# A change to a kernel

A Trainium2 kernel in raw Bass. Each change is traced through the code before it is run; then its result is given, and at the end why.

## The inputs

From the reference program:

~~~python
kernel_name = 'mk_sandwich_d1_jaxref_r4_687e42'
~~~

The reference program's inputs, by name, type and shape:

~~~text
L0_attn_x: float32 [8, 512, 256]
L0_attn_W_in: float32 [1088, 256]
L0_attn_dw_weight: float32 [512, 4]
L0_attn_dw_bias: float32 [512]
L0_attn_W_bc: float32 [4096, 512]
L0_attn_W_out: float32 [256, 512]
L0_attn_skip: float32 [512]
L0_attn_A_log: float32 [32, 32]
L0_attn_dt_bias: float32 [32]
L0_ffn_W1: float32 [1024, 256]
L0_ffn_b1: float32 [1024]
L0_ffn_W2: float32 [256, 1024]
L0_ffn_b2: float32 [256]
~~~

## The kernel

This version passes the check below. Parts that the changes do not touch are left out, as marked.

~~~python
from contextlib import ExitStack
import concourse.bass as bass
from concourse import mybir
F32 = mybir.dt.float32
ALU = mybir.AluOpType
ACT = mybir.ActivationFunctionType
AX = mybir.AxisListType
P = 128
B, T, D = 8, 512, 256
TT = T // P
KD = D // P
DI = 512
KI = DI // P
# ... lines 14 to 18 left out
FF = 1024
KF = FF // P
# ... lines 21 to 29 left out
    def __init__(self, ctx, nc, name, per, step=1, credited=True):
        self.sem, self.per, self.step = ctx.enter_context(nc.semaphore(name)), per, step
        self.given = per if credited else 0
    def at(self, b, item):
        return (b * self.per + self.given + item + 1) * self.step
class Own:
    def __init__(self, sem):
        self.sem, self.n = sem, 0
    def one(self):
        self.n += 1
        return 1
# ... lines 41 to 44 left out
def project(nc, a, dram):
    with ExitStack() as ctx:
        def sb(name, shape):
            return ctx.enter_context(nc.sbuf_tensor(name, shape, F32))
        def sem(name):
            return ctx.enter_context(nc.semaphore(name))
# ... lines 51 to 66 left out
        gate = sb("gate", [P, KI, T])
        svg = sb("svg", [P, KI, T])
# ... lines 69 to 82 left out
        def sig(name, per, step=1, credited=True):
# ... lines 84 to 87 left out
        const_set = sem("p_const_set")
# ... lines 89 to 114 left out
        with nc.Block() as block:
            @block.sync
            def _(sp):
# ... lines 118 to 123 left out
                with sp.Fori(0, B) as b:
# ... lines 125 to 129 left out
                    sp.dma_start(dram["gateT"][b], gate.ap()).then_inc(gate_stored.sem, gate_stored.step)
# ... lines 131 to 141 left out
                    sp.dma_start(dram["svgT"][b], svg.ap()).then_inc(svg_stored.sem, svg_stored.step)
# ... lines 143 to 196 left out
            def _(act):
# ... lines 198 to 200 left out
                act.wait_ge(const_set, 4)
# ... lines 202 to 209 left out
                def body(b, last):
# ... lines 211 to 227 left out
                    for i in range(KI):
                        act.wait_ge(tile_made.sem, tile_made.at(b, KI + i))
                        act.activation(gate[:, i, :], ps_w[(KI + i) % BANKS].ap(), ACT.Silu).then_inc(gate_ready.sem, gate_ready.step)
# ... lines 231 to 245 left out
            def _(dve):
                for s in (var_ready, xn_ready, one_ez_ready, steps_ready, conv_ready, svg_ready):
                    dve.sem_inc(s.sem, s.given * s.step)
                dve.memset(vraw.ap(), 0.0).then_inc(const_set, 1)
                dve.memset(zero.ap(), 0.0).then_inc(const_set, 1)
                dve.memset(E.ap(), 1.0).then_inc(const_set, 1)
                dve.memset(eps.ap(), LN_EPS).then_inc(const_set, 1)
                dve.wait_ge(consts_in, 96)
                dve.wait_ge(const_set, 4)
                own = Own(own_dve)
                def layernorm(b):
# ... lines 257 to 268 left out
                    for t in range(TT):
                        dve.tensor_scalar(xn[:, t, :], x[:, t, :], mv[:, t, 0:1], rstd[:, t:t + 1],
                                          ALU.subtract, ALU.mult).then_inc(xn_ready.sem, xn_ready.step)
                def convolve(b, taps_):
                    for k in taps_:
                        for i in range(KI):
# ... lines 275 to 277 left out
                            if k == 0:
                                dve.tensor_scalar(conv[:, i, :], src, taps[:, i, 0:1], dw_bias[:, i:i + 1],
                                                  ALU.mult, ALU.add).then_inc(own.sem, own.one())
                            else:
                                ins = dve.scalar_tensor_tensor(out=conv[:, i, :], in0=src, scalar=taps[:, i, k:k + 1],
                                                               in1=conv[:, i, :], op0=ALU.mult, op1=ALU.add)
# ... lines 284 to 286 left out
                def one_plus_exp(b):
# ... lines 288 to 290 left out
                    dve.tensor_scalar(w.ap(), ez.ap(), 1.0, None, ALU.add).then_inc(one_ez_ready.sem, one_ez_ready.step)
                def step_sizes(b):
# ... lines 293 to 298 left out
                    dve.tensor_tensor(dt.ap(), dt.ap(), ez.ap(), ALU.mult).then_inc(own.sem, own.one())
                    dve.wait_ge(exps_ready.sem, exps_ready.at(b, 2))
                    dve.tensor_scalar(kd.ap(), ek.ap(), 1.0, 1.0 / K_MAX, ALU.add, ALU.mult).then_inc(own.sem, own.one())
                    dve.wait_ge(own.sem, own.n)
                    dve.tensor_tensor(dt.ap(), dt.ap(), lz.ap(), ALU.mult).then_inc(own.sem, own.one())
# ... lines 304 to 307 left out
                    dve.tensor_tensor(kd.ap(), kd.ap(), dt.ap(), ALU.mult).then_inc(own.sem, own.one())
                    dve.wait_ge(own.sem, own.n)
                    dve.tensor_scalar(kd.ap(), kd.ap(), 1.0, None, ALU.add).then_inc(own.sem, own.one())
                    dve.wait_ge(own.sem, own.n)
                    for c in range(2):
                        dve.tensor_tensor_scan(E[:, c, 1:], halves(kd)[:, c, :], halves(zero)[:, c, :], 1.0,
                                               ALU.mult, ALU.add).then_inc(own.sem, own.one())
                    dve.wait_ge(own.sem, own.n)
                    dve.reciprocal(halves(e_inv), E[:, :, 1:]).then_inc(own.sem, own.one())
                    dve.tensor_tensor(halves(beta), halves(dt), E[:, :, 0:C], ALU.mult).then_inc(own.sem, own.one())
                    dve.wait_ge(own.sem, own.n)
                    dve.scalar_tensor_tensor(out=n_alpha.ap(), in0=dt.ap(), scalar=-1.0, in1=e_inv.ap(),
                                             op0=ALU.mult, op1=ALU.mult).then_inc(own.sem, own.one())
                    dve.tensor_copy(e_last.ap(), halves(e_inv)[:, :, C - 1]).then_inc(own.sem, own.one())
                    dve.wait_ge(own.sem, own.n)
                    dve.tensor_tensor(gd.ap(), n_alpha.ap(), beta.ap(), ALU.mult).then_inc(steps_ready.sem, steps_ready.step)
                def body(b, last):
# ... lines 325 to 333 left out
                    for i in range(KI):
                        dve.wait_ge(val_ready.sem, val_ready.at(b, i))
                        dve.scalar_tensor_tensor(out=svg[:, i, :], in0=val[:, i, :], scalar=skip[:, i:i + 1],
                                                 in1=gate[:, i, :], op0=ALU.mult, op1=ALU.mult).then_inc(svg_ready.sem, svg_ready.step)
# ... lines 338 to 345 left out
def mix(nc, a, dram):
# ... lines 347 to 350 left out
    with ExitStack() as ctx:
        def sb(name, shape):
            return ctx.enter_context(nc.sbuf_tensor("m_" + name, shape, F32))
        def ps(name):
            return ctx.enter_context(nc.psum_tensor("m_ps_" + name, [P, T], F32))
        def sem(name):
            return ctx.enter_context(nc.semaphore("m_" + name))
        def sig(name, per, step=1, credited=True):
# ... lines 359 to 365 left out
        one = sb("one", [P, 1])
# ... lines 367 to 403 left out
        const_set = sem("const_set")
# ... lines 405 to 421 left out
        sums_made = sig("sums_made", HG)
# ... lines 423 to 456 left out
        with nc.Block() as block:
            @block.sync
            def _(sp):
# ... lines 460 to 512 left out
                sp.wait_ge(const_set, 6)
# ... lines 514 to 551 left out
            def _(pe):
                for s in (a_made, *val_used, sums_made, scales_made, g_made, kT_made, dX_made, y_made, even_outputs):
                    pe.sem_inc(s.sem, s.given * s.step)
                pe.wait_ge(consts_in, 80)
                pe.wait_ge(const_set, 6)
# ... lines 557 to 569 left out
                def sum_squares(b, group):
# ... lines 571 to 575 left out
                    mm.then_inc(sums_made.sem, sums_made.step)
# ... lines 577 to 688 left out
            def _(act):
# ... lines 690 to 693 left out
                act.wait_ge(const_set, 6)
# ... lines 695 to 716 left out
                def evacuate(b, group, j, loads=True):
# ... lines 718 to 721 left out
                    act.wait_ge(sums_made.sem, sums_made.at(b, group - 1))
# ... lines 723 to 727 left out
                def norms(b, group):
                    act.wait_ge(sums_made.sem, sums_made.at(b, group))
# ... lines 730 to 816 left out
            def _(dve):
# ... lines 818 to 820 left out
                dve.memset(one.ap(), 1.0).then_inc(const_set, 1)
                dve.memset(scale_rows.ap(), 0.0).then_inc(const_set, 1)
                dve.memset(e_end.ap(), 1.0).then_inc(const_set, 1)
                dve.memset(factor.ap(), 1.0).then_inc(const_set, 1)
                dve.memset(ps_y.ap(), 0.0).then_inc(const_set, 1)
                dve.memset(carry.ap(), 1.0).then_inc(const_set, 1)
                own = Own(own_dve)
                dve.wait_ge(const_set, 6)
# ... lines 829 to 840 left out
                def step_psi(b, half, first, last):
                    for i in range(first, last):
# ... lines 843 to 845 left out
                        if i % 2 == 0:
                            dve.tensor_tensor(prod.ap().rearrange("p r k c -> p r (k c)"),
                                              psi[:, half, t].rearrange("p r k c -> p r (k c)"),
                                              shear[:, half, t].rearrange("p k c -> p (k c)").unsqueeze(1
                                              ).to_broadcast([P, 2, 2 * HALF * NC]), ALU.mult).then_inc(steps.sem, steps.one())
                        else:
                            ins = dve.tensor_tensor(psi[:, half, t + 1], psi[:, half, t],
                                                    prod[:, :, ::-1, :], ALU.add)
                            ins.then_inc(steps.sem, steps.one()) if t < C - 1 else ins.then_inc(stepped.sem, stepped.step)
                def step_rows(b, half, t):
                    before = steps.n
                    for row in range(2):
                        if t:
                            dve.wait_ge(steps.sem, before if row else before - 1)
                        dve.tensor_tensor(prod[:, row], psi[:, half, t, row], shear[:, half, t],
                                          ALU.mult).then_inc(steps.sem, steps.one())
                    for row in range(2):
                        dve.wait_ge(steps.sem, before + 1 + row)
                        ins = dve.tensor_tensor(psi[:, half, t + 1, row], psi[:, half, t, row],
                                                prod[:, row, ::-1, :], ALU.add)
                        ins.then_inc(steps.sem, steps.one()) if row == 0 or t < C - 1 else ins.then_inc(stepped.sem, stepped.step)
                def log_sum(b, group):
                    dve.wait_ge(log_ready.sem, log_ready.at(b, group))
                    dve.tensor_tensor_scan(det[group % 2].ap(), carry.ap().rearrange("p c t -> p (c t)"),
                                           det[group % 2].ap(), 0.0, ALU.mult, ALU.add).then_inc(sum_ready.sem, sum_ready.step)
# ... lines 871 to 877 left out
                def scales(b, group, between):
                    dve.wait_ge(compact_in.sem, compact_in.at(b, (group + 1) * NJ - 1))
                    dve.tensor_scalar(compact.ap(), compact.ap(), NORM_EPS, None, ALU.add).then_inc(own.sem, own.one())
# ... lines 881 to 886 left out
                    dve.tensor_tensor(compact.ap(), compact.ap(), factor.ap(), ALU.mult).then_inc(rows_ready.sem, rows_ready.step)
# ... lines 888 to 895 left out
                def body(b, last):
                    for group in range(HG):
# ... lines 898 to 912 left out
                        dve.tensor_tensor(r4[:, 0:2, :], r4[:, 0:2, :], ps_g[:, 0:2, :], ALU.mult).then_inc(own.sem, own.one())
# ... lines 914 to 916 left out
                        dve.tensor_tensor(r4[:, 2:4, :], r4[:, 2:4, :], ps_g[:, 2:4, :], ALU.mult).then_inc(scaled.sem, scaled.step)
# ... lines 918 to 923 left out
                        dve.tensor_tensor(by_chunk(k.ap()), over_rows_of(r4[:, 0, :]),
                                          psi_g[:, :, 0, :, 0:C], ALU.mult).then_inc(own.sem, own.one())
                        kz_made = own.n
                        advance(1)
                        dve.tensor_tensor(by_chunk(kt.ap()), over_rows_of(r4[:, 1, :]),
                                          psi_g[:, :, 1, :, 1:], ALU.mult).then_inc(own.sem, own.one())
# ... lines 930 to 933 left out
                        dve.tensor_tensor(r4[:, 2:4, :], r4[:, 2:4, :],
                                          det[s].ap().unsqueeze(1).to_broadcast([P, 2, T]), ALU.mult).then_inc(own.sem, own.one())
                        c_scaled = own.n
                        dve.wait_ge(own.sem, kx_made)
                        dve.tensor_tensor(k.ap(), k.ap(), kt.ap(), ALU.add).then_inc(k_ready.sem, k_ready.step)
# ... lines 939 to 941 left out
                        dve.tensor_tensor(by_chunk(kt.ap()), over_rows_of(r4[:, 2, :]),
                                          psi_g[:, :, 1, :, 1:], ALU.mult).then_inc(own.sem, own.one())
                        advance(1)
                        dve.tensor_tensor(by_chunk(q[s].ap())[:, ::-1], over_rows_of(r4[:, 3, :]),
                                          psi_g[:, :, 0, :, 1:], ALU.mult).then_inc(raw_used.sem, raw_used.step)
# ... lines 947 to 955 left out
                        dve.tensor_tensor(end.ap(), det_end.unsqueeze(1).to_broadcast([P, 2, NC]), e_end[:, :, group, :],
                                          ALU.mult).then_inc(own.sem, own.one())
# ... lines 958 to 960 left out
                        dve.tensor_tensor(coef.ap(), psi_g[:, ::-1, ::-1, :, C].rearrange("p r k c -> p k r c"),
                                          end.ap().unsqueeze(2).to_broadcast([P, 2, 2, NC]),
                                          ALU.mult).then_inc(coef_ready.sem, coef_ready.step)
# ... lines 964 to 970 left out
                        for c in range(NC - 1):
                            if c:
                                dve.tensor_tensor(V.ap(), dX[:, c], X[:, c - 1], ALU.add).then_inc(own.sem, own.one())
# ... lines 974 to 977 left out
                            dve.tensor_tensor(cross.ap(), coef[:, :, :, c].unsqueeze(3).to_broadcast([P, 2, 2, DH]),
                                              into.unsqueeze(1).to_broadcast([P, 2, 2, DH]), ALU.mult).then_inc(own.sem, own.one())
# ... lines 980 to 985 left out
                            if c == NC // 2:
                                for two in range(2):
                                    heads = slice(two * 2, two * 2 + 2)
                                    dve.wait_ge(g_made.sem, g_made.at(b, group))
                                    dve.tensor_tensor(g[:, heads, :].rearrange("p h (c t) -> p h c t", c=PAIRS),
                                                      ps_g[:, heads, 0:PAIRS * C].rearrange("p h (c t) -> p h c t", c=PAIRS),
                                                      causal.ap().unsqueeze(1).unsqueeze(1).to_broadcast([P, 2, PAIRS, C]),
                                                      ALU.mult).then_inc(g_ready.sem, g_ready.step)
# ... lines 994 to 1000 left out
def ffn(nc, a, dram, out):
    F32R = mybir.dt.float32r
    with ExitStack() as ctx:
        def sb(name, shape, dt=F32):
            return ctx.enter_context(nc.sbuf_tensor("f_" + name, shape, dt))
        def sem(name):
            return ctx.enter_context(nc.semaphore("f_" + name))
        def sig(name, per, step=1, credited=True):
            return Signal(ctx, nc, "f_" + name, per, step, credited)
        ident = sb("ident", [P, P])
        ones = sb("ones", [P, P])
        w_out = sb("w_out", [P, KI, D])
        w1 = sb("w1", [P, KD, FF])
        w2 = sb("w2", [P, KF, D])
# ... lines 1015 to 1017 left out
        t2 = sb("t2", [P, KF, D], F32R)
        b1 = sb("b1", [P, KF])
        b2 = sb("b2", [P, D])
        eps = sb("eps", [P, 1])
        total = sb("total", [P, 2])
        half = sb("half", [P, 2])
        nhalf = sb("nhalf", [P, 2])
        y = [sb(f"y{s}", [P, KI, T]) for s in range(2)]
        gate = [sb(f"gate{s}", [P, KI, T]) for s in range(2)]
        svg = [sb(f"svg{s}", [P, KI, T]) for s in range(2)]
        x = [sb(f"x{s}", [P, TT, D]) for s in range(2)]
        x1 = [sb(f"x1{s}", [P, TT, D]) for s in range(2)]
        proj = sb("proj", [P, TT, D])
        stats = sb("stats", [P, TT, 6])
        mv = [sb(f"mv{n}", [P, TT, 2]) for n in range(3)]
        sd = [sb(f"sd{n}", [P, TT]) for n in range(3)]
        rstd = [sb(f"rstd{n}", [P, TT]) for n in range(3)]
        on = sb("on", [P, TT, D])
        xn = sb("xn", [P, TT, D])
        xh = sb("xh", [P, KD, T], F32R)
        xl = sb("xl", [P, KD, T], F32R)
        g = sb("g", [P, KF, T])
        gh = sb("gh", [P, KF, T], F32R)
        gl = sb("gl", [P, KF, T], F32R)
        o2 = sb("o2", [P, TT, D])
        res = sb("res", [P, TT, D])
        ps_o = [ctx.enter_context(nc.psum_tensor(f"f_ps_o{k}", [P, 2, D], F32)) for k in range(2)]
        ps_x = [ctx.enter_context(nc.psum_tensor(f"f_ps_x{k}", [P, T], F32)) for k in range(KD)]
        ps_h = [ctx.enter_context(nc.psum_tensor(f"f_ps_h{k}", [P, T], F32)) for k in range(2)]
        ps_2 = [ctx.enter_context(nc.psum_tensor(f"f_ps_2{k}", [P, 2, D], F32)) for k in range(2)]
        consts_in = sem("consts_in")
        weights_in = sem("weights_in")
        const_set = sem("const_set")
        sums_made = sem("sums_made")
        ternary_ready = sem("ternary_ready")
        x_in = [sig(f"x_in{s}", 1, 16) for s in range(2)]
        y_in = [sig(f"y_in{s}", 3, 16) for s in range(2)]
        gated = sig("gated", 1)
        proj_made = sig("proj_made", 1)
        proj_ready = sig("proj_ready", 2)
        proj_used = sig("proj_used", 1)
        x1_ready = sig("x1_ready", 1)
        var_ready = sig("var_ready", 2)
        sd_ready = sig("sd_ready", 2)
        var2_ready = sig("var2_ready", 1)
        sd2_ready = sig("sd2_ready", 1)
        xn_ready = sig("xn_ready", 1)
        xT_made = sig("xT_made", 1)
        xh_ready = sig("xh_ready", KD)
        xl_ready = sig("xl_ready", KD)
        h_made = sig("h_made", KF)
        g_ready = sig("g_ready", KF)
        gh_ready = sig("gh_ready", KF)
        gl_ready = sig("gl_ready", KF)
        o2_made = sig("o2_made", 1)
        o2_ready = sig("o2_ready", 1)
        res_ready = sig("res_ready", 1)
        res_stored = sig("res_stored", 1, 16)
        own_dve, own_pool = sem("own_dve"), sem("own_pool")
        def rows(eng, body):
            for s in range(2):
                body(s, s, 0, 3)
            with eng.Fori(1, B // 2 - 1) as i:
                for s in range(2):
                    body(i * 2 + s, s, i, 3)
            for s in range(2):
                body(B - 2 + s, s, B // 2 - 1, 1 - s)
        with nc.Block() as block:
            @block.sync
            def _(sp):
                for dst, src in ((ident, a["ident"]), (b1, a["b1"])):
                    sp.dma_start(dst.ap(), src).then_inc(consts_in, 16)
                sp.dma_start(b2.ap(), a["b2"].to_broadcast([P, D])).then_inc(consts_in, 16)
                for s in (*x_in, *y_in):
                    sp.sem_inc(s.sem, s.given * s.step)
                def load_gates(b, s):
                    for dst, name in ((gate, "gateT"), (svg, "svgT")):
                        sp.dma_start(dst[s].ap(), dram[name][b]).then_inc(y_in[s].sem, y_in[s].step)
                def load_y(b, s):
                    src = dram["yT"][b].rearrange("g c t -> (g c) t").rearrange("(k p) t -> p k t", p=P)
# ... lines 1098 to 1109 stand in the diff
                    for s in range(2):
                        sp.wait_ge(gated.sem, gated.at(i * 2 + s, 0))
                        load_gates(i * 2 + s + 2, s)
                        sp.wait_ge(proj_made.sem, proj_made.at(i * 2 + s, 0))
                        load_y(i * 2 + s + 2, s)
                        sp.wait_ge(x1_ready.sem, x1_ready.at(i * 2 + s, 0))
                        load_x(i * 2 + s + 2, s)
            @block.gpsimd
            def _(pool):
# ... lines 1119 to 1125 stand in the diff
                    pool.wait_ge(own.sem, own.n)
                    pool.sem_clear(own.sem)
                    own.n = 0
                rows(pool, body)
            @block.tensor
            def _(pe):
                for s in (proj_made, xT_made, h_made, o2_made):
                    pe.sem_inc(s.sem, s.given * s.step)
                pe.wait_ge(consts_in, 64)
                def project_out(b, s, t):
                    if t == 0:
                        pe.wait_ge(gated.sem, gated.at(b, 0))
                        pe.wait_ge(proj_ready.sem, proj_ready.at(b, -1))
                    for k in range(KI):
                        mm = pe.matmul(ps_o[t // 2][:, t % 2, :], y[s][:, k, t * P:(t + 1) * P], w_out[:, k, :],
                                       start=(k == 0), stop=(k == KI - 1), skip_group_check=True)
                    if t == TT - 1:
                        mm.then_inc(proj_made.sem, proj_made.step)
                def transpose_xn(b):
                    pe.wait_ge(xn_ready.sem, xn_ready.at(b, 0))
                    pe.wait_ge(xl_ready.sem, xl_ready.at(b, -1))
                    for k in range(KD):
                        for t in range(TT):
                            mm = pe.transpose(ps_x[k][:, t * P:(t + 1) * P], xn[:, t, k * P:(k + 1) * P], ident.ap())
                    mm.then_inc(xT_made.sem, xT_made.step)
                for t in range(TT):
                    project_out(0, 0, t)
                    if t == 0:
                        pe.wait_ge(const_set, 4)
                        pe.matmul(ps_h[0][:, 0:2], ones.ap(), total.ap(), start=True, stop=True).then_inc(sums_made, 1)
                for t in range(TT):
                    project_out(1, 1, t)
                transpose_xn(0)
                pe.wait_ge(ternary_ready, 2)
                def body(b, s, i, left):
                    pe.wait_ge(xl_ready.sem, xl_ready.at(b, KD - 1))
                    for f in range(KF):
                        pe.wait_ge(g_ready.sem, g_ready.at(b, f - 2))
                        for k in range(KD):
                            for part in (xh, xl):
                                mm = pe.matmul(ps_h[f % 2].ap(), t1[:, k, f * P:(f + 1) * P], part[:, k, :],
                                               start=(k == 0 and part is xh), stop=(k == KD - 1 and part is xl))
                        mm.then_inc(h_made.sem, h_made.step)
                    if left > 1:
                        for t in range(TT):
                            project_out(b + 2, s, t)
                    if left:
                        transpose_xn(b + 1)
                    pe.wait_ge(gl_ready.sem, gl_ready.at(b, KF - 1))
                    pe.wait_ge(o2_ready.sem, o2_ready.at(b, -1))
                    for t in range(TT):
                        for f in range(KF):
                            for part in (gh, gl):
                                mm = pe.matmul(ps_2[t // 2][:, t % 2, :], part[:, f, t * P:(t + 1) * P], t2[:, f, :],
                                               start=(f == 0 and part is gh), stop=(f == KF - 1 and part is gl),
                                               skip_group_check=True)
                    mm.then_inc(o2_made.sem, o2_made.step)
                rows(pe, body)
            @block.scalar
            def _(act):
                for s in (sd_ready, sd2_ready, proj_ready, xh_ready, g_ready, gh_ready, res_stored):
                    act.sem_inc(s.sem, s.given * s.step)
                act.wait_ge(consts_in, 64)
                act.wait_ge(const_set, 4)
                def deviation(b, n):
                    act.wait_ge(var_ready.sem, var_ready.at(b, n))
                    act.activation(sd[n].ap(), mv[n][:, :, 1], ACT.Sqrt, bias=eps.ap()).then_inc(sd_ready.sem, sd_ready.step)
                def copy_projection(b):
                    act.wait_ge(proj_made.sem, proj_made.at(b, 0))
                    act.wait_ge(proj_used.sem, proj_used.at(b, -1))
                    for n in range(2):
                        act.activation(proj[:, 2 * n:2 * n + 2, :], ps_o[n].ap(), ACT.Copy).then_inc(proj_ready.sem, proj_ready.step)
                def high_part(b):
                    act.wait_ge(xT_made.sem, xT_made.at(b, 0))
                    act.wait_ge(h_made.sem, h_made.at(b, -1))
                    for k in range(KD):
                        act.activation(xh[:, k, :], ps_x[k].ap(), ACT.Copy).then_inc(xh_ready.sem, xh_ready.step)
                def store(b):
                    act.wait_ge(res_ready.sem, res_ready.at(b, 0))
                    act.dma_start(out[b].rearrange("(t p) d -> p t d", p=P), res.ap()).then_inc(res_stored.sem, res_stored.step)
                copy_projection(0)
                deviation(0, 0)
                deviation(0, 1)
                copy_projection(1)
                high_part(0)
                deviation(1, 0)
                def body(b, s, i, left):
                    act.wait_ge(o2_made.sem, o2_made.at(b, -1))
                    for f in range(KF):
                        act.wait_ge(h_made.sem, h_made.at(b, f))
                        act.wait_ge(gl_ready.sem, gl_ready.at(b - 1, f))
                        act.activation(g[:, f, :], ps_h[f % 2].ap(), ACT.Gelu, bias=b1[:, f:f + 1]).then_inc(g_ready.sem, g_ready.step)
                        act.wait_ge(g_ready.sem, g_ready.at(b, f))
                        act.activation(gh[:, f, :], g[:, f, :], ACT.Copy).then_inc(gh_ready.sem, gh_ready.step)
                    if not (isinstance(b, int) and b == 0):
                        store(b - 1)
                    if left:
                        deviation(b + 1, 1)
                    if left > 1:
                        copy_projection(b + 2)
                    if left:
                        high_part(b + 1)
                    if left > 1:
                        deviation(b + 2, 0)
                    act.wait_ge(var2_ready.sem, var2_ready.at(b, 0))
                    act.activation(sd[2].ap(), mv[2][:, :, 1], ACT.Sqrt, bias=eps.ap()).then_inc(sd2_ready.sem, sd2_ready.step)
                rows(act, body)
                store(B - 1)
                act.wait_ge(res_stored.sem, res_stored.at(B - 1, 0))
            @block.vector
            def _(dve):
                for s in (var_ready, var2_ready, proj_used, x1_ready, xn_ready, xl_ready, gl_ready, o2_ready, res_ready):
                    dve.sem_inc(s.sem, s.given * s.step)
                own = Own(own_dve)
                dve.memset(ones.ap(), 1.0).then_inc(const_set, 1)
                dve.memset(eps.ap(), LN_EPS).then_inc(const_set, 1)
                def moments(src, n, signal):
                    for t in range(TT):
                        dve.bn_stats(stats[:, t, :], src(t)).then_inc(own.sem, own.one())
                    dve.wait_ge(own.sem, own.n)
                    for t in range(TT):
                        ins = dve.bn_aggr(mv[n][:, t, :], stats[:, t, :])
                        ins.then_inc(own.sem, own.one()) if t < TT - 1 else ins.then_inc(signal.sem, signal.step)
                def normalise(dst, src, n, count=None):
                    for t in range(TT):
                        ins = dve.tensor_scalar(dst[:, t, :], src(t), mv[n][:, t, 0:1], rstd[n][:, t:t + 1],
                                                ALU.subtract, ALU.mult)
                        ins.then_inc(own.sem, own.one()) if count is None or t < TT - 1 else ins.then_inc(count.sem, count.step)
                def projection_moments(b):
                    dve.wait_ge(proj_ready.sem, proj_ready.at(b, 1))
                    moments(lambda t: proj[:, t, :], 0, var_ready)
                def first_residual(b, s, i):
                    dve.wait_ge(sd_ready.sem, sd_ready.at(b, 0))
                    dve.reciprocal(rstd[0].ap(), sd[0].ap()).then_inc(own.sem, own.one())
                    dve.wait_ge(own.sem, own.n)
                    normalise(on, lambda t: proj[:, t, :], 0, proj_used)
                    dve.wait_ge(own.sem, own.n)
                    dve.wait_ge(proj_used.sem, proj_used.at(b, 0))
                    dve.wait_ge(x_in[s].sem, x_in[s].at(i, 0))
                    dve.tensor_tensor(x1[s].ap(), x[s].ap(), on.ap(), ALU.add).then_inc(x1_ready.sem, x1_ready.step)
                    dve.wait_ge(x1_ready.sem, x1_ready.at(b, 0))
                    moments(lambda t: x1[s][:, t, :], 1, var_ready)
                def second_norm(b, s):
                    dve.wait_ge(sd_ready.sem, sd_ready.at(b, 1))
                    dve.reciprocal(rstd[1].ap(), sd[1].ap()).then_inc(own.sem, own.one())
                    dve.wait_ge(own.sem, own.n)
                    dve.wait_ge(xT_made.sem, xT_made.at(b, -1))
                    normalise(xn, lambda t: x1[s][:, t, :], 1, xn_ready)
                def low_part(b):
                    dve.wait_ge(h_made.sem, h_made.at(b, -1))
                    for k in range(KD):
                        dve.wait_ge(xh_ready.sem, xh_ready.at(b, k))
                        dve.tensor_tensor(xl[:, k, :], ps_x[k].ap(), xh[:, k, :].bitcast(F32), ALU.subtract).then_inc(xl_ready.sem, xl_ready.step)
                dve.wait_ge(weights_in, 32)
                flat = [w.ap().rearrange("p k o -> p (k o)") for w in (w1, w2)]
                for n in range(2):
                    dve.tensor_reduce(total[:, n:n + 1], flat[n], AX.X, ALU.add,
                                      apply_absolute_value=True).then_inc(const_set, 1)
                dve.wait_ge(sums_made, 1)
                dve.tensor_scalar(half.ap(), ps_h[0][:, 0:2], 1.0 / (D * FF), NORM_EPS, ALU.mult, ALU.max).then_inc(own.sem, own.one())
                dve.wait_ge(own.sem, own.n)
                dve.tensor_scalar(nhalf.ap(), half.ap(), -0.5, None, ALU.mult).then_inc(own.sem, own.one())
                dve.wait_ge(own.sem, own.n)
                dve.tensor_scalar(half.ap(), half.ap(), 0.5, None, ALU.mult).then_inc(own.sem, own.one())
                dve.wait_ge(own.sem, own.n)
                for n, (w, tern) in enumerate(((flat[0], t1), (flat[1], t2))):
                    dve.tensor_scalar(above.ap(), w, half[:, n:n + 1], None, ALU.is_gt).then_inc(own.sem, own.one())
                    dve.tensor_scalar(below.ap(), w, nhalf[:, n:n + 1], None, ALU.is_lt).then_inc(own.sem, own.one())
                    dve.wait_ge(own.sem, own.n)
# ... lines 1295 to 1300 stand in the diff
                projection_moments(1)
                low_part(0)
                dve.wait_ge(own.sem, own.n)
                dve.sem_clear(own.sem)
                own.n = 0
                def body(b, s, i, left):
                    dve.wait_ge(o2_made.sem, o2_made.at(b, -1))
                    for f in range(KF):
                        dve.wait_ge(gh_ready.sem, gh_ready.at(b, f))
                        dve.tensor_tensor(gl[:, f, :], g[:, f, :], gh[:, f, :].bitcast(F32), ALU.subtract).then_inc(gl_ready.sem, gl_ready.step)
                        if left and f == KF // 2 - 1:
                            first_residual(b + 1, 1 - s, i + s)
                    if left:
                        second_norm(b + 1, 1 - s)
                    if left > 1:
                        projection_moments(b + 2)
                    if left:
                        low_part(b + 1)
                    dve.wait_ge(o2_made.sem, o2_made.at(b, 0))
                    for half_ in range(2):
                        ins = dve.tensor_tensor(o2[:, 2 * half_:2 * half_ + 2, :], ps_2[half_].ap(),
                                                b2.ap().unsqueeze(1).to_broadcast([P, 2, D]), ALU.add)
                        ins.then_inc(o2_ready.sem, o2_ready.step) if half_ else ins.then_inc(own.sem, own.one())
                    dve.wait_ge(own.sem, own.n)
                    dve.wait_ge(o2_ready.sem, o2_ready.at(b, 0))
                    moments(lambda t: o2[:, t, :], 2, var2_ready)
                    dve.wait_ge(sd2_ready.sem, sd2_ready.at(b, 0))
                    dve.reciprocal(rstd[2].ap(), sd[2].ap()).then_inc(own.sem, own.one())
                    dve.wait_ge(own.sem, own.n)
                    normalise(o2, lambda t: o2[:, t, :], 2)
                    dve.wait_ge(own.sem, own.n)
                    dve.wait_ge(res_stored.sem, res_stored.at(b, -1))
                    dve.tensor_tensor(res.ap(), x1[s].ap(), o2.ap(), ALU.add).then_inc(res_ready.sem, res_ready.step)
                    dve.wait_ge(own.sem, own.n)
                    dve.sem_clear(own.sem)
                    own.n = 0
                rows(dve, body)
def build(nc, a, out):
    def scratch(name, *shape):
        return nc.dram_tensor("scratch_" + name, shape, F32, kind="Internal").ap()
    dram = {
        "shear": scratch("shear", B, 2, H, T), "beta": scratch("beta", B, H, T), "dt": scratch("dt", B, H, T),
        "e_inv": scratch("e_inv", B, H, T), "gd": scratch("gd", B, H, T), "e_end": scratch("e_end", B, H, NC),
        "valT": scratch("valT", B, P, KI, T), "gateT": scratch("gateT", B, P, KI, T),
        "svgT": scratch("svgT", B, P, KI, T), "u": scratch("u", B, P, HG, TT, HP * DH),
        "norm": scratch("norm", 2, NJ * HP, T), "yT": scratch("yT", B, HG, HP * DH, T),
    }
    project(nc, a, dram)
    mix(nc, a, dram)
    ffn(nc, a, dram, out)
_OUTS = [((B, T, D), "float32")]
def kernel(L0_attn_x, L0_attn_W_in, L0_attn_dw_weight, L0_attn_dw_bias, L0_attn_W_bc, L0_attn_W_out, L0_attn_skip,
           L0_attn_A_log, L0_attn_dt_bias, L0_ffn_W1, L0_ffn_b1, L0_ffn_W2, L0_ffn_b2):
    import numpy as np
    import concourse.bacc as _bacc
    from concourse.bass_utils import run_bass_kernel_spmd as _run
    def tiles(v):
        v = np.asarray(v)
        return v.reshape(-1, P, *v.shape[1:]).swapaxes(0, 1)
    w_in = np.asarray(L0_attn_W_in)
    steps = w_in[2 * DI:].reshape(H, 2, D)
    w_bc = np.asarray(L0_attn_W_bc).reshape(HG, HP, NJ, N, KI, P)
    p = np.arange(P)
    arrays = {
        "x": L0_attn_x,
        "w_inT": np.concatenate([w_in[:2 * DI], steps[:, 0], steps[:, 1]]).T,
        "taps": tiles(L0_attn_dw_weight), "dw_bias": tiles(L0_attn_dw_bias), "skip": tiles(L0_attn_skip),
        "dt_bias": np.repeat(np.asarray(L0_attn_dt_bias), TT).reshape(P, 1),
        "w_bcT": w_bc.transpose(0, 2, 5, 4, 1, 3).reshape(HG, NJ, P, KI * P),
        "a_log": np.asarray(L0_attn_A_log).reshape(HG, P).T,
        "w_outT": np.asarray(L0_attn_W_out).T,
        "w1T": np.asarray(L0_ffn_W1).T, "b1": tiles(L0_ffn_b1),
        "w2T": np.asarray(L0_ffn_W2).T, "b2": np.asarray(L0_ffn_b2).reshape(1, D),
        "ident": np.eye(P, dtype=np.float32),
        "head_sum": (p[:, None] // N == np.arange(N)[None]).astype(np.float32),
        "causal": (p[:, None] <= p[None]).astype(np.float32),
        "head_block": np.repeat((p[:, None] // N == np.arange(HP)[None]).astype(np.float32), DH, axis=1),
    }
    arrays = {k: np.ascontiguousarray(v) for k, v in arrays.items()}
    nc = _bacc.Bacc("TRN2", target_bir_lowering=False, num_devices=1)
# ... lines 1381 to 1386 left out
~~~

## The check

Each version is built for the chip and then run in the instruction-level simulator with its race detector on. The run must end, and the outputs must be finite and agree with the reference within bounds. A version can fail by a data race, a semaphore race, a deadlock, NaN or inf, wrong values, a read of memory that it has not written, or a refusal by the build. The simulator fills memory that was never written with NaN and refuses most reads of bytes that still belong to an earlier tile. The race detector takes semaphore waits and drains, with what follows from them, as order. Queue order serves between TensorE's matmuls and transposes, except in the row-tile case below; on another engine it does not order a compute instruction's write after an earlier compute instruction's read, whatever the distance. It also counts as data races, when nothing orders them, two engines on one PSUM bank and 32-partition quadrant, reads included; two matmuls from different row tiles of one tiling mode into one bank and quadrant; and two Pool instructions in which different Q7 cores both read or both write the same 16 partitions, the cores being counted from each operand's start partition. A wait on an engine's compute instruction covers its earlier compute instructions. Most reads of SBUF or PSUM bytes last written under another tensor's name are refused, padding included.

## Change 1, to the kernel above

~~~diff
--- before.py
+++ after.py
@@ -1098,12 +1098,12 @@
                     sp.dma_start(y[s].ap(), src).then_inc(y_in[s].sem, y_in[s].step)
                 def load_x(b, s):
                     sp.dma_start(x[s].ap(), a["x"][b].rearrange("(t p) d -> p t d", p=P)).then_inc(x_in[s].sem, x_in[s].step)
+                sp.dma_start(w1.ap(), a["w1T"].rearrange("(k p) o -> p k o", p=P)).then_inc(weights_in, 16)
+                sp.dma_start(w2.ap(), a["w2T"].rearrange("(k p) o -> p k o", p=P)).then_inc(weights_in, 16)
                 for s in range(2):
                     load_y(s, s)
                     load_gates(s, s)
                     if s == 0:
-                        sp.dma_start(w1.ap(), a["w1T"].rearrange("(k p) o -> p k o", p=P)).then_inc(weights_in, 16)
-                        sp.dma_start(w2.ap(), a["w2T"].rearrange("(k p) o -> p k o", p=P)).then_inc(weights_in, 16)
                         sp.dma_start(w_out.ap(), a["w_outT"].rearrange("(k p) o -> p k o", p=P)).then_inc(consts_in, 16)
                     load_x(s, s)
                 with sp.Fori(0, B // 2 - 1) as i:
@@ -1119,7 +1119,11 @@
                 pool.sem_inc(gated.sem, gated.given * gated.step)
                 own = Own(own_pool)
                 def body(b, s, i, left):
+                    if isinstance(b, int) and b == 0:
+                        return
                     pool.wait_ge(y_in[s].sem, y_in[s].at(i, 2))
+                    if isinstance(b, int) and b == 1:
+                        pool.wait_ge(gated.sem, gated.at(0, 0))
                     pool.tensor_tensor(y[s].ap(), y[s].ap(), gate[s].ap(), ALU.mult).then_inc(own.sem, own.one())
                     pool.wait_ge(own.sem, own.n)
                     pool.tensor_tensor(y[s].ap(), y[s].ap(), svg[s].ap(), ALU.add).then_inc(gated.sem, gated.step)
@@ -1295,6 +1299,10 @@
                     dve.tensor_tensor(tern.ap().rearrange("p k o -> p (k o)"), above.ap(), below.ap(),
                                       ALU.subtract).then_inc(ternary_ready, 1)
                     dve.wait_ge(ternary_ready, n + 1)
+                dve.wait_ge(y_in[0].sem, y_in[0].at(0, 2))
+                dve.tensor_tensor(y[0].ap(), y[0].ap(), gate[0].ap(), ALU.mult).then_inc(own.sem, own.one())
+                dve.wait_ge(own.sem, own.n)
+                dve.tensor_tensor(y[0].ap(), y[0].ap(), svg[0].ap(), ALU.add).then_inc(gated.sem, gated.step)
                 projection_moments(0)
                 first_residual(0, 0, 0)
                 second_norm(0, 0)
~~~

### Trace

1. Hunks, in order.
- Hunk 1 (SP): the `w1` and `w2` loads (`weights_in`, +16 each) move ahead of the `for s in range(2)` loop. `w_out` (`consts_in`) stays inside `if s == 0`.
- Hunk 2 (Pool): `body` returns at once for b = 0. For b = 1 it adds `pool.wait_ge(gated.sem, gated.at(0, 0))`. It touches `y_in`, `gated` and `own_pool`.
- Hunk 3 (DVE): the gating of batch 0 is added after the ternary loop. It waits on `y_in[0]`, computes `y[0]*gate[0]` (+1 on `own_dve`) and then `y[0]+svg[0]` (+1 on `gated`).

2. Hunk 1. Does any count change? `weights_in` still gets 2×16 = 32, matching `dve.wait_ge(weights_in, 32)`. `consts_in` gets `ident`, `b1`, `b2` and `w_out`, 64 in total, matching the waits for 64. Each wait is for the full total, so issue order is irrelevant. This hunk is closed.

3. Semaphore values. `at(b, item) = (b*per + given + item + 1)*step`.
- `gated`: per 1, given 1, so the credit is 1. `at(0,0)` = 2 and `at(1,0)` = 3.
- `y_in[0]`: per 3, step 16, credit 48. `at(0,2)` = (0+3+2+1)×16 = 96, which is the credit plus three DMAs. The DVE wait therefore covers `y[0]`, `gate[0]` and `svg[0]`. The reloads of slot 0 sit behind `gated.at(0,0)` = 2.

4. Pool. For b = 0 the return skips the `y_in[0]` wait, both ops and the `own` clear. `own.n` stays 0 and `own_pool` stays 0. For b = 1 Pool waits for `y_in[1]` ≥ 96, then `gated` ≥ 2, which needs the credit plus the DVE increment. In the `Fori` trips b is `i * 2 + s`, not an int. In the tail, b = 6 and 7 are ints that match neither test. So the value 2 on `gated` can come only from DVE's new add, because every Pool increment after the credit stands behind the b = 1 wait.

5. When does DVE reach that add? The DVE program order before it is:
- `dve.wait_ge(weights_in, 32)`, met by SP with no dependence on `gated`;
- two memsets and two `tensor_reduce`, bringing `const_set` to 4;
- `dve.wait_ge(sums_made, 1)`;
- the `half`/`nhalf` ops and the ternary loop;
- the new gating, which increments `gated`.

The increment of `gated` therefore comes after `sums_made` ≥ 1.

6. Who increments `sums_made`? In `ffn` it is `sem("sums_made")`, a plain semaphore with no credit. It is not in PE's credit list `(proj_made, xT_made, h_made, o2_made)`. The only increment is in the PE prologue:
`for t in range(TT): project_out(0, 0, t)`, then `if t == 0:` `pe.wait_ge(const_set, 4)` and `pe.matmul(ps_h[0][:, 0:2], ...).then_inc(sums_made, 1)`.
That matmul follows `project_out(0, 0, 0)`, whose first line for t = 0 is `pe.wait_ge(gated.sem, gated.at(b, 0))`, a wait for 2.

7. Can the matmul get past that wait? The Trainium skill, "PSUM — Partial Sum Buffer", states that matmuls start and complete in program order and that the Vector queue is strict FIFO. The `sums_made` matmul cannot start before the four `project_out` matmuls, and those stand behind `gated` ≥ 2. The DVE add cannot start before the wait on `sums_made`.

8. The state by hand:
- `gated` = 1 (credit only).
- PE waits for `gated` ≥ 2.
- DVE waits for `sums_made` ≥ 1, with the value at 0.
- Pool waits for `gated` ≥ 2.
- SP, on trip i = 0, waits for `gated.at(0,0)` = 2.
- ACT in `copy_projection(0)` waits for `proj_made.at(0,0)` = 2, with only the credit of 1 given.

PE waits on DVE and DVE waits on PE. Before the change Pool supplied the increment needing only `y_in[0]`, so no cycle existed. The cycle now holds on every schedule.

9. Remaining places.
- The new DVE operands are fp32 SBUF tensors of shape [128, 4, 512], all starting at partition 0, so both inputs start in one quadrant and are legal.
- The DMAs write `y[0]`, `gate[0]` and `svg[0]` under those names before the reads.
- `dve.wait_ge(own.sem, own.n)` orders the multiply before the add.
- The preceding ternary op is closed by `dve.wait_ge(ternary_ready, n + 1)`.
- The following `projection_moments(0)` touches `proj` and `stats`, not `y`.
- No new tensors are allocated.
- Pool's credit and DVE's increment of `gated` are unordered against each other, but a wait for 2 needs both. DVE's increment is never reached in any case.

10. Weighing. The build has nothing new to refuse, and `project` and `mix` are unchanged. No racing access or semaphore increment executes before the stall in the `ffn` prologue. The cycle `gated` → PE → `sums_made` → DVE → `gated` is certain and is met first. The forecast is a deadlock.

Verdict before the run: it deadlocks (chance of passing: 2 in 100).

### Result

The version deadlocked.

~~~text
DeadlockException: Deadlock detected!
simulate(): machine quiescent with 16 timeline(s) still parked — deadlock:
  core 0 I-10424: parked on SemWait { wait: SyncWait { sync_type: semaphore, id: 195, ant_name: Some("f_gated"), wait_mode: sem_ge_imm, wait_value: Some(2), wait_reg: None }, receive_overhead_ns: 35 }
  core 0 I-10474: parked on SemWait { wait: SyncWait { sync_type: semaphore, id: 195, ant_name: Some("f_gated"), wait_mode: sem_ge_imm, wait_value: Some(2), wait_reg: None }, receive_overhead_ns: 12 }
  core 0 I-11375: parked on SemWait { wait: SyncWait { sync_type: semaphore, id: 196, ant_name: Some("f_proj_made"), wait_mode: sem_ge_imm, wait_value: Some(2), wait_reg: None }, receive_overhead_ns: 4 }
  core 0 I-11837: parked on SemWait { wait: SyncWait { sync_type: semaphore, id: 189, ant_name: Some("f_sums_made"), wait_mode: sem_ge_imm, wait_value: Some(1), wait_reg: None }, receive_overhead_ns: 7 }
[cut]
~~~

## Trying a fix

Step 8 of the trace found this cycle. The two `f_gated` waits for 2 are among its PE, Pool and SP waits. `f_proj_made` for 2 is ACT's and `f_sums_made` for 1 is DVE's. PE must issue the sums matmul before its first gated projection.

~~~diff
--- before.py
+++ after.py
@@ -1153,9 +1153,8 @@
                             mm = pe.transpose(ps_x[k][:, t * P:(t + 1) * P], xn[:, t, k * P:(k + 1) * P], ident.ap())
                     mm.then_inc(xT_made.sem, xT_made.step)
+                pe.wait_ge(const_set, 4)
+                pe.matmul(ps_h[0][:, 0:2], ones.ap(), total.ap(), start=True, stop=True).then_inc(sums_made, 1)
                 for t in range(TT):
                     project_out(0, 0, t)
-                    if t == 0:
-                        pe.wait_ge(const_set, 4)
-                        pe.matmul(ps_h[0][:, 0:2], ones.ap(), total.ap(), start=True, stop=True).then_inc(sums_made, 1)
                 for t in range(TT):
                     project_out(1, 1, t)
~~~

The sums matmul needs only `const_set` 4, which DVE reaches from the weight loads, so `sums_made` no longer depends on `gated`. DVE then gates batch 0 and releases PE and Pool. All totals and allocations stay the same. `ps_h[0]` is next written behind `ternary_ready` 2, after DVE has read the sums. The hidden risk is two engines incrementing `gated`, but Pool's value 3 follows its wait for 2, so a pass is likely. Chance of passing: 93 in 100.

The patched version passed the check.

The run confirms that no second fault was hidden; the patched version was not run on a chip. The patch cures the cycle, keeps all of the change and adds no effective order, since the gating already stood behind the sums. "needs only `const_set` 4" is false: `pe.wait_ge(consts_in, 64)` stands ahead as well. "PE must issue" is too strong: DVE's gating could instead precede its `sums_made` wait, which was not tried.

## Why change 1 failed

The rule comes from the code: a wait holds whatever follows it on its engine, so an increment may not stand behind a wait that itself depends on that increment. In the passing kernel the same PE lines were safe because Pool raised `gated` for batch 0 after waiting only on `y_in[0]` and on its own multiply.

A chip would hang too (not run): the Trainium skill, "Debugging Trainium Hangs", names unsatisfiable semaphore waits as a cause of hangs.

The trace in hindsight. Steps 5 to 8 decided it, and the cycle they name is the one the run showed. Step 5 has one detail out of order: the two memsets come before `dve.wait_ge(weights_in, 32)`, and only the two `tensor_reduce` follow it; all four `const_set` increments still precede the `sums_made` wait, so the conclusion stands. The trace named no second fault. The patched version keeps the DVE gating and the Pool waits, so it also tests the step 9 point: the credit and the DVE increment of `gated` are unordered against each other, but a wait for 2 counts both, and the run passed.

To carry over. When a semaphore increment moves to another engine in raw Bass, list every wait that stands before it on the new engine and follow each to its incrementing instruction. Check that none of those stands behind a wait on the moved increment, directly or through further waits.
